# A change to a kernel

A Trainium2 kernel in raw Bass. Each change is traced through the code before it is run; then its result is given, and at the end why.

## The inputs

The reference program's inputs, by name, type and shape:

~~~text
x: float32 [16, 64, 128, 128]
L0_conv_spec_w1_r: float32 [64, 64, 16, 16]
L0_conv_spec_w1_i: float32 [64, 64, 16, 16]
L0_conv_spec_w2_r: float32 [64, 64, 16, 16]
L0_conv_spec_w2_i: float32 [64, 64, 16, 16]
L0_conv_conv_w: float32 [64, 64]
L0_conv_conv_b: float32 [64]
L0_conv_k1_base: float32 [64, 64]
L0_conv_k1_spline: float32 [64, 64, 8]
L0_conv_k1_scaler: float32 [64, 64]
L0_conv_k2_base: float32 [64, 64]
L0_conv_k2_spline: float32 [64, 64, 8]
L0_conv_k2_scaler: float32 [64, 64]
~~~

## The kernel

This version passes the check below. Parts that the changes do not touch are left out, as marked.

~~~python
from contextlib import ExitStack
import numpy as np
import concourse.bass as bass
from concourse import mybir
F32 = mybir.dt.float32
ALU = mybir.AluOpType
ACT = mybir.ActivationFunctionType
AX = mybir.AxisListType
P = 128
B, C, H, W = 16, 64, 128, 128
G = 32
CG = C // G
MODES = 16
EPS = 1e-5
ORDER, GRID = 3, 5
KNOT = 2.0 / GRID
NB = GRID + ORDER
EDGE = (NB + ORDER) * KNOT / 2
KNOTS = [(k + 0.5) * KNOT for k in range(NB // 2 + 1)]
NK = len(KNOTS)
F_SILU, F_X, F_ABS, F_CUBES, F_SQUARE, F_CUBE = 0, 1, 2, 3, 3 + 2 * NK, 4 + 2 * NK
NF = 5 + 2 * NK
NS = MODES + 1
NU = 2 * MODES + 1
CH_GRP = 8
N_GRP = C // CH_GRP
MIX_ROWS = 8
MIX_BUFS = 3
MIX_CHUNKS = 2 * MODES // MIX_ROWS
S_BANK = 8
PAIRS = B // 2
TN = 1024
TH = TN // W
TILES_PAIR = H * W // TN
TILES = PAIRS * TILES_PAIR
MM = 512
RING = 2
HH = TH // 2
# ... lines 39 to 61 left out
def build(nc, x, w1_r, w1_i, w2_r, w2_i, conv_w, conv_b, k1_base, k1_spline, k1_scaler,
          k2_base, k2_spline, k2_scaler, dft_h, dft_w, inv_h, inv_w, pick, ident, out):
    modes_dram = nc.dram_tensor("modes_scratch", [2 * MODES, 2 * B, MODES * C], F32, kind="Internal").ap()
    rows_dram = nc.dram_tensor("rows_scratch", [B, H, 2 * MODES * C], F32, kind="Internal").ap()
    with ExitStack() as keep:
        def held(name, shape):
            return keep.enter_context(nc.sbuf_tensor(name, shape, F32))
        kan_b = [held(f"kan_b{l}", [P, 1]) for l in range(2)]
# ... lines 70 to 78 left out
        x_loaded = keep.enter_context(nc.semaphore("x_loaded"))
        rows_loaded = keep.enter_context(nc.semaphore("rows_loaded"))
        inverse_rows(nc, locals())
        second_half(nc, locals())
def first_half(nc, t):
    with ExitStack() as ctx:
        def sb(name, shape):
            return ctx.enter_context(nc.sbuf_tensor(name, shape, F32))
# ... lines 87 to 91 left out
        with ExitStack() as inner:
            t["rs_signed"] = inner.enter_context(nc.sbuf_tensor("rs_signed", [P, 2, B], F32))
            t["mix_w"] = [inner.enter_context(nc.sbuf_tensor(f"mix_w{i}", [P, C, MIX_ROWS, MODES], F32))
                          for i in range(MIX_BUFS)]
            t["modes_doubled"] = [inner.enter_context(nc.semaphore(f"modes_doubled{i}")) for i in range(2)]
            t["mix_loaded"] = [inner.enter_context(nc.semaphore(f"mix_loaded{k}")) for k in range(MIX_CHUNKS)]
            statistics(nc, t)
            mix_modes(nc, t)
def load_mix_part(nc, t, k, part, o0, n_o):
    half, rows = k // (MODES // MIX_ROWS), k % (MODES // MIX_ROWS) * MIX_ROWS
    src = ((t["w1_r"], t["w1_i"]), (t["w2_r"], t["w2_i"]))[half][part]
    nc.sync.dma_start(t["mix_w"][k % MIX_BUFS][part * C:(part + 1) * C, bass.ds(o0, n_o)],
                      src[:, bass.ds(o0, n_o), rows:rows + MIX_ROWS, :]).then_inc(t["mix_loaded"][k], 16)
def place(j):
    if isinstance(j, int):
        return j // TILES_PAIR, j % TILES_PAIR, j % RING, j % 2
    return (j >> 4) & (PAIRS - 1), j & (TILES_PAIR - 1), j & (RING - 1), j & 1
def tile_in_dram(a, pair, k):
    v = a.rearrange("(p i) c (t h) w -> p (i c) t (h w)", i=2, h=TH)
    return v[bass.ds(pair, 1), :, bass.ds(k, 1), :].rearrange("p c t n -> (p c) (t n)")
def load_tile(sp, t, where):
    pair, k, slot, par = where
    x_in = t["x"].rearrange("(p i) c (t n h) w -> p t n c i (h w)", i=2, n=2, h=HH)
    rows_in = t["rows_dram"].rearrange("(p i) (t n h) (q o) -> p i t n q h o", i=2, n=2, h=HH, o=C)
    for n in range(2):
        dst = t["x_ring"][n * C:(n + 1) * C, bass.ds(slot, 1), :].rearrange("c a (i m) -> c (a i) m", i=2)
        sp.dma_start(dst, x_in[bass.ds(pair, 1), bass.ds(k, 1), n].rearrange("p t c i m -> (p t c) i m"))\
          .then_inc(t["x_loaded"], 16)
        for i in range(2):
            at = n * C + i * 2 * MODES
            dst = t["rows_t"][at:at + 2 * MODES, bass.ds(par, 1), :, :].rearrange("q a h o -> q (a h) o")
            sp.dma_start(dst, rows_in[bass.ds(pair, 1), i, bass.ds(k, 1), n].rearrange("p t q h o -> (p t q) h o"))\
              .then_inc(t["rows_loaded"], 16)
def prepare_weights(nc, t):
    conv_two, conv_bias, kan_w, inv_w_sb = t["conv_two"], t["conv_bias"], t["kan_w"], t["inv_w_sb"]
    with ExitStack() as ctx:
        def sb(name, shape):
            return ctx.enter_context(nc.sbuf_tensor(name, shape, F32))
        def sem(name):
            return ctx.enter_context(nc.semaphore(name))
        PAD = ORDER + 1
# ... lines 133 to 142 left out
        turned = [ctx.enter_context(nc.psum_tensor(f"turned{i}", [P, C], F32)) for i in range(2)]
# ... lines 144 to 149 left out
        def _(sp):
            loads = [(eye[:], t["ident"])]
            for l, (b_, s_, c_) in enumerate(((t["k1_base"], t["k1_spline"], t["k1_scaler"]),
                                              (t["k2_base"], t["k2_spline"], t["k2_scaler"]))):
                loads += [(spline[l][:], s_), (scaler[l][:], c_), (mats[l][:, F_SILU, 0, :], b_)]
            loads += [(conv_nat[:, d, :], t["conv_w"]) for d in range(2)]
            for dst, src in loads:
                sp.dma_start(dst, src).then_inc(natural_loaded, 16)
            for d in range(2):
                sp.dma_start(conv_bias[d * C:(d + 1) * C, :],
                             t["conv_b"].rearrange("(c a) -> c a", a=1)).then_inc(consts_loaded, 16)
            sp.dma_start(inv_w_sb[:], t["inv_w"]).then_inc(consts_loaded, 16)
            sp.wait_ge(natural_loaded, 16 * len(loads))
            for l in range(2):
                sp.wait_ge(bias_ready, l + 1)
                sp.dma_start(t["kan_b"][l][C:P, :], t["kan_b"][l][0:C, :]).then_inc(consts_loaded, 16)
            sp.wait_ge(consts_loaded, 80)
        n_loads = 1 + 2 * 3 + 2
        @block.vector
        def _(dve):
            links = [0]
            def link(ins):
                links[0] += 1
                ins.then_inc(worked, 1)
                dve.wait_ge(worked, links[0])
# ... lines 175 to 177 left out
            for l in range(2):
# ... lines 179 to 222 left out
                nc.vector.tensor_copy(m[:, F_ABS, :], first)
                nc.vector.tensor_reduce(t["kan_b"][l][0:C, :], zero, AX.X, ALU.add).then_inc(bias_ready, 1)
                link(nc.vector.memset(both[l][:], 0.0))
                nc.vector.tensor_copy(mats[l][:, :, 1, :], mats[l][:, :, 0, :]).then_inc(doubled, 1)
            for n, (l, f) in enumerate(jobs):
                dve.wait_ge(turn_done, n + 1)
                if l is None:
                    nc.vector.tensor_copy(conv_two[:], turned[n % 2][:]).then_inc(turn_kept, 1)
                else:
                    nc.vector.tensor_copy(kan_w[l][:, f, :], turned[n % 2][:]).then_inc(turn_kept, 1)
        @block.tensor
        def _(pe):
            pe.wait_ge(natural_loaded, 16 * n_loads)
            pe.wait_ge(doubled, 2)
            for n, (l, f) in enumerate(jobs):
                src = conv_nat[:] if l is None else mats[l][:, f, :, :]
                if n >= 2:
                    pe.wait_ge(turn_kept, n - 1)
                nc.tensor.matmul(turned[n % 2][:], src.rearrange("o d i -> o (d i)"), eye[:],
                                 start=True, stop=True).then_inc(turn_done, 1)
def forward(nc, t):
    modes, stats = t["modes"], t["stats"]
    with ExitStack() as ctx:
        def sb(name, shape):
            return ctx.enter_context(nc.sbuf_tensor(name, shape, F32))
        def sem(name):
            return ctx.enter_context(nc.semaphore(name))
        PARTS = 8
        QC = C // PARTS
# ... lines 252 to 255 left out
        along_h = [ctx.enter_context(nc.psum_tensor(f"along_h{i}", [P, CH_GRP, NU], F32)) for i in range(4)]
        along_w = [ctx.enter_context(nc.psum_tensor(f"along_w{i}", [C, S_BANK, 2, 2 * MODES], F32)) for i in range(3)]
# ... lines 258 to 265 left out
        def _(sp):
            def load(par, b):
                for q in range(PARTS):
                    src = t["x"][b].rearrange("c h w -> h c w") if isinstance(b, int) else \
                        t["x"][bass.ds(b, 1)].rearrange("a c h w -> h (a c) w")
                    sp.dma_start(img[:, par, q * QC:(q + 1) * QC, :],
                                 src[:, q * QC:(q + 1) * QC, :]).then_inc(img_loaded[par][q], 16)
            sp.dma_start(dft_h_sb[:], t["dft_h"]).then_inc(tables_loaded, 16)
            sp.dma_start(dft_w_sb[:], t["dft_w"]).then_inc(tables_loaded, 16)
            load(0, 0)
            load(1, 1)
            with sp.Fori(1, B // 2) as b2:
                for par in range(2):
                    sp.wait_ge(modes_kept, 2 * b2 + par)
                    load(par, 2 * b2 + par)
        @block.vector
        def _(dve):
            with dve.Fori(0, B // 2) as b2:
                for par in range(2):
                    b = 2 * b2 + par
                    for q in range(PARTS):
                        dve.wait_ge(img_loaded[par][q], 16 * (b2 + 1))
                        for g in range(q * QC // CG, (q + 1) * QC // CG):
                            ins = nc.vector.bn_stats(stats[:, bass.ds(b, 1), g, :],
                                                     img[:, par, CG * g:CG * (g + 1), :].rearrange("p c w -> p (c w)"))
                    dve.wait_ge(along_w_done, b + 1)
                    for i in range(3):
                        n = min(S_BANK, NS - S_BANK * i)
                        ins = nc.vector.tensor_copy(
                            modes[0:C, S_BANK * i:S_BANK * i + n, :, :, bass.ds(b, 1)].rearrange("p s g m b -> p (s g m) b"),
                            along_w[i][:, 0:n, :, :].rearrange("p s g (m b) -> p (s g m) b", b=1))
                    ins.then_inc(modes_kept, 1)
        @block.tensor
        def _(pe):
            pe.sem_inc(modes_kept, 1)
            pe.wait_ge(tables_loaded, 32)
            with pe.Fori(0, B // 2) as b2:
                for par in range(2):
                    b = 2 * b2 + par
                    for g in range(N_GRP):
                        if g % (QC // CH_GRP) == 0:
                            pe.wait_ge(img_loaded[par][g * CH_GRP // QC], 16 * (b2 + 1))
                        pe.wait_ge(freq_ready, N_GRP * b + (g + 1))
                        for c in range(CH_GRP):
                            ins = nc.tensor.matmul(along_h[g % 4][:, c, :], img[:, par, CH_GRP * g + c, :],
                                                   dft_h_sb[:], start=True, stop=True)
                        ins.then_inc(along_h_done, 1)
                    pe.wait_ge(freq_ready, N_GRP * b + (N_GRP + 4))
                    pe.wait_ge(modes_kept, b + 1)
                    for s in range(NS):
                        dst = along_w[s // S_BANK][:, s % S_BANK, :, :].rearrange("p g m -> p (g m)")
                        ins = nc.tensor.matmul(dst, freq[:, par, s, :], dft_w_sb[:, 0, :],
                                               start=True, stop=(s == 0))
                        if s > 0:
                            ins = nc.tensor.matmul(dst, freq[:, par, MODES + s, :], dft_w_sb[:, 1, :],
                                                   start=False, stop=True)
                    ins.then_inc(along_w_done, 1)
        @block.scalar
        def _(act):
            act.sem_inc(freq_ready, 4)
            with act.Fori(0, B // 2) as b2:
                for par in range(2):
                    b = 2 * b2 + par
                    for g in range(N_GRP):
                        act.wait_ge(along_h_done, N_GRP * b + (g + 1))
                        nc.scalar.activation(freq[:, par, :, CH_GRP * g:CH_GRP * (g + 1)],
                                             along_h[g % 4][:].rearrange("p c u -> p u c"),
                                             ACT.Copy).then_inc(freq_ready, 1)
def statistics(nc, t):
    modes, stats = t["modes"], t["stats"]
    conv_two, conv_bias, image_rs, pair_bias = t["conv_two"], t["conv_bias"], t["image_rs"], t["pair_bias"]
    with ExitStack() as ctx:
        def sb(name, shape):
            return ctx.enter_context(nc.sbuf_tensor(name, shape, F32))
        def sem(name):
            return ctx.enter_context(nc.semaphore(name))
# ... lines 342 to 357 left out
        ps_mean = ctx.enter_context(nc.psum_tensor("ps_mean", [P, B, G], F32))
        ps_var = ctx.enter_context(nc.psum_tensor("ps_var", [P, B, G], F32))
        ps_bias = [ctx.enter_context(nc.psum_tensor(f"ps_bias{i}", [P, PAIRS], F32)) for i in range(2)]
# ... lines 361 to 366 left out
        def _(sp):
            sp.dma_start(pick_sb[:], t["pick"]).then_inc(pick_loaded, 16)
            for k, ss in enumerate((slice(0, S_BANK), slice(S_BANK, NS))):
                for part in range(2):
                    src = modes[0:C, ss, :, part * MODES:(part + 1) * MODES, :]
                    dst = modes[C:P, ss, :, (1 - part) * MODES:(2 - part) * MODES, :]
                    sp.dma_start(dst.rearrange("p s g k b -> p (s g) (k b)"),
                                 src.rearrange("p s g k b -> p (s g) (k b)")).then_inc(t["modes_doubled"][k], 16)
                for part in range(2):
                    load_mix_part(nc, t, k, part, 0, C)
        @block.tensor
        def _(pe):
            pe.wait_ge(set_up, 2)
            for eo in range(2):
                ins = nc.tensor.matmul(ps_mean[:], avg[:], stats[:, :, :, 3 * eo + 1], start=(eo == 0), stop=(eo == 1))
            ins.then_inc(mean_done, 1)
            pe.wait_ge(dev_ready, 1)
            for eo in range(2):
                nc.tensor.matmul(ps_var[:], avg_sq[:], stats[:, :, :, 3 * eo + 2], start=(eo == 0), stop=False)
            for eo in range(2):
                ins = nc.tensor.matmul(ps_var[:], avg_sq[:], dev_sq[:, eo], start=False, stop=(eo == 1))
            ins.then_inc(var_done, 1)
            pe.wait_ge(rm_ready, 1)
            for i in range(2):
                rows = slice(i * C, (i + 1) * C)
                ins = nc.tensor.matmul(ps_bias[i][rows, :], conv_two[rows, :], pair_rm[rows, :], start=True, stop=True,
                                       tile_position=(i * C, i * C))
            ins.then_inc(bias_done, 1)
        @block.scalar
        def _(act):
            act.wait_ge(var_ready, 1)
            nc.scalar.activation(root[:], var[:], ACT.Sqrt).then_inc(root_ready, 1)
        @block.vector
        def _(dve):
            links = [0]
            def link(ins):
                links[0] += 1
                ins.then_inc(chain, 1)
                dve.wait_ge(chain, links[0])
            nc.vector.memset(avg[:], 0.5 / P).then_inc(set_up, 1)
            nc.vector.memset(avg_sq[:], 1.0 / (CG * H * W)).then_inc(set_up, 1)
            dve.wait_ge(mean_done, 1)
            link(nc.vector.tensor_copy(mean_bg[:], ps_mean[:]))
            for eo in range(2):
                link(nc.vector.tensor_tensor(dev[:, eo], stats[:, :, :, 3 * eo + 1], mean_bg[:], ALU.subtract))
            n_half = CG * W // 2
            nc.vector.scalar_tensor_tensor(out=dev_sq[:], in0=dev[:], scalar=float(n_half), in1=dev[:],
                                           op0=ALU.mult, op1=ALU.mult).then_inc(dev_ready, 1)
            def pick_own(k, src, dst):
                link(nc.vector.tensor_tensor(picked[:, k], src[:], pick_sb[:].unsqueeze(1).to_broadcast([P, B, G]),
                                             ALU.mult))
                link(nc.vector.tensor_reduce(dst[:], picked[:, k], AX.X, ALU.add))
            dve.wait_ge(pick_loaded, 16)
            pick_own(0, mean_bg, mean_c)
            dve.wait_ge(var_done, 1)
            pick_own(1, ps_var, var)
            link(nc.vector.tensor_scalar(var[:], var[:], EPS, None, ALU.add))
            dve.sem_inc(var_ready, 1)
            dve.wait_ge(root_ready, 1)
            link(nc.vector.reciprocal(quot[:], root[:]))
            link(nc.vector.tensor_tensor(quot[:], quot[:], var[:], ALU.mult))
            link(nc.vector.tensor_tensor(doubled[:], quot[:], root[:], ALU.add))
            link(nc.vector.tensor_scalar(doubled[:], doubled[:], 0.5, None, ALU.mult))
            link(nc.vector.reciprocal(rs_c[:], doubled[:]))
            for half in range(2):
                rows = slice(half * C, (half + 1) * C)
                link(nc.vector.tensor_copy(pair_mean[rows, :], mean_c[rows, half:B:2]))
                link(nc.vector.tensor_tensor(pair_rm[rows, :], rs_c[rows, half:B:2], pair_mean[rows, :], ALU.mult))
            dve.sem_inc(rm_ready, 1)
            link(nc.vector.tensor_copy(image_rs[:], rs_c[:]))
            dve.wait_ge(bias_done, 1)
            for i in range(2):
                rows = slice(i * C, (i + 1) * C)
                link(nc.vector.tensor_scalar(pair_bias[rows, :], ps_bias[i][rows, :], -1.0, conv_bias[rows, 0:1],
                                             ALU.mult, ALU.add))
            for part in range(2):
                link(nc.vector.tensor_copy(t["rs_signed"][:, part, :], rs_c[:]))
            link(nc.vector.tensor_scalar(t["rs_signed"][C:P, 0, :], rs_c[C:P, :], -1.0, None, ALU.mult))
            dve.wait_ge(t["modes_doubled"][0], 32)
            for half in range(2):
                rows = slice(half * C, (half + 1) * C)
                dc = modes[rows, 0, 0, half * MODES, :]
                link(nc.vector.scalar_tensor_tensor(out=dc, in0=mean_c[rows, :], scalar=-float(H * W), in1=dc,
                                                    op0=ALU.mult, op1=ALU.add))
def mix_modes(nc, t):
    modes, modes_dram, rs_signed = t["modes"], t["modes_dram"], t["rs_signed"]
    with ExitStack() as ctx:
        def sb(name, shape):
            return ctx.enter_context(nc.sbuf_tensor(name, shape, F32))
        def sem(name):
            return ctx.enter_context(nc.semaphore(name))
        normed = [sb(f"normed{i}", [P, MODES + 1, 2, B]) for i in range(2)]
        mixed = [sb(f"mixed{i}", [2 * B, MODES * C]) for i in range(2)]
        ps = [ctx.enter_context(nc.psum_tensor(f"mix_ps{i}", [C, 2, MM], F32)) for i in range(2)]
        cleared = sem("mix_cleared")
        normed_ready, mix_done, mix_kept = sem("normed_ready"), sem("mix_done"), sem("mix_kept")
        stored = [sem(f"mix_stored{i}") for i in range(2)]
        block = ctx.enter_context(nc.Block())
        CHUNK = MIX_ROWS // 2
        @block.vector
        def _(dve):
            nc.vector.memset(normed[0][:, MODES, :, :], 0.0).then_inc(cleared, 1)
            nc.vector.memset(normed[1][:, MODES, :, :], 0.0).then_inc(cleared, 1)
            for quarter in range(4):
                half, x0 = quarter // 2, quarter % 2 * S_BANK
                if quarter == 1:
                    dve.wait_ge(t["modes_doubled"][1], 32)
                with dve.Fori(0, S_BANK // 2) as x2:
                    for u in range(2):
                        xx = 2 * x2 + (u + x0)
                        s = xx if half == 0 else xx * -1 + MODES
                        dve.wait_ge(mix_done, xx + (MODES * half + 1))
                        nc.vector.tensor_tensor(
                            normed[u][:, 0:MODES, :, :].rearrange("p k r b -> p r k b"),
                            modes[:, bass.ds(s, 1), half, :, :].rearrange("p s (r k) b -> p (s r) k b", r=2),
                            rs_signed[:].unsqueeze(2).to_broadcast([P, 2, MODES, B]),
                            ALU.mult).then_inc(normed_ready, 1)
        @block.tensor
        def _(pe):
            pe.sem_inc(mix_done, 2)
            pe.wait_ge(cleared, 2)
            for k in range(MIX_CHUNKS):
                pe.wait_ge(t["mix_loaded"][k], 32 if k < 2 else 16 * MIX_ROWS)
                with pe.Fori(0, CHUNK) as x2:
                    for u in range(2):
                        row = 2 * x2 + u
                        pe.wait_ge(normed_ready, row + (MIX_ROWS * k + 1))
                        pe.wait_ge(mix_kept, row + (MIX_ROWS * k + 1))
                        for ky in range(MODES):
                            ins = nc.tensor.matmul(
                                ps[u][:, ky // 8, (ky % 8) * C:(ky % 8 + 1) * C],
                                normed[u][:, ky:ky + 2, :, :].rearrange("p k r b -> p (k r b)"),
                                t["mix_w"][k % MIX_BUFS][:, :, bass.ds(row, 1), ky].rearrange("p o x -> p (o x)"),
                                start=True, stop=True)
                        ins.then_inc(mix_done, 1)
        @block.scalar
        def _(act):
            act.sem_inc(mix_kept, 2)
            act.sem_inc(stored[0], 16)
            act.sem_inc(stored[1], 16)
            with act.Fori(0, MODES) as x2:
                for u in range(2):
                    act.wait_ge(mix_done, 2 * x2 + (u + 3))
                    act.wait_ge(stored[u], 16 * (x2 + 1))
                    nc.scalar.activation(mixed[u][:], ps[u][0:2 * B, :, :].rearrange("p a n -> p (a n)"),
                                         ACT.Copy).then_inc(mix_kept, 1)
        @block.sync
        def _(sp):
            for k in range(MIX_CHUNKS):
                if MIX_BUFS <= k + 2 < MIX_CHUNKS:
                    sp.wait_ge(mix_done, MIX_ROWS * k + 2)
                with sp.Fori(0, CHUNK) as x2:
                    for u in range(2):
                        n = 2 * x2 + (u + MIX_ROWS * k)
                        sp.wait_ge(mix_kept, n + 3)
                        sp.dma_start(modes_dram[bass.ds(n, 1)].rearrange("a q f -> (a q) f"),
                                     mixed[u][:]).then_inc(stored[u], 16)
                        if k + 2 < MIX_CHUNKS:
                            load_mix_part(nc, t, k + 2, u, x2 * (C // CHUNK), C // CHUNK)
            for u in range(2):
                sp.wait_ge(stored[u], 16 * (MODES + 1))
def inverse_rows(nc, t):
    modes_dram, rows_dram = t["modes_dram"], t["rows_dram"]
    with ExitStack() as ctx:
        def sb(name, shape):
            return ctx.enter_context(nc.sbuf_tensor(name, shape, F32))
        def sem(name):
            return ctx.enter_context(nc.semaphore(name))
        K = 4 * MODES
        BANKS = 2 * MODES * C // MM
# ... lines 537 to 539 left out
        ps = [[ctx.enter_context(nc.psum_tensor(f"rows_ps{u}{k}", [H, MM], F32)) for k in range(BANKS)]
# ... lines 541 to 545 left out
        rows_stored = [[sem(f"rows_stored{p}{u}") for u in range(2)] for p in range(2)]
        src = modes_dram.rearrange("k (q b) f -> (k q) b f", b=B)
        block = ctx.enter_context(nc.Block())
        @block.sync
        def _(sp):
            def load(pair, p):
                for u in range(2):
                    sp.dma_start(spec[p][u * K:(u + 1) * K, :],
                                 src[:, bass.ds(2 * pair + u, 1), :].rearrange("k b f -> k (b f)"))\
                      .then_inc(spec_loaded[p], 16)
            def store(pair, p, u):
                sp.dma_start(rows_dram[bass.ds(2 * pair + u, 1)].rearrange("a h f -> (a h) f"),
                             rows[p][u][:]).then_inc(rows_stored[p][u], 16)
            for u in range(2):
                sp.dma_start(inv_h_sb[u][u * K:(u + 1) * K], t["inv_h"]).then_inc(inv_h_loaded, 16)
            load(0, 0)
            load(1, 1)
            with sp.Fori(0, PAIRS // 2 - 1) as pair2:
                for p in range(2):
                    pair = 2 * pair2 + p
                    for u in range(2):
                        sp.wait_ge(rows_kept[u], BANKS * pair + 2 * BANKS)
                        store(pair, p, u)
                    load(pair + 2, p)
            for u in range(2):
                sp.wait_ge(rows_stored[0][u], 32)
            load_tile(sp, t, place(0))
            for pair in range(PAIRS - 2, PAIRS):
                for u in range(2):
                    sp.wait_ge(rows_kept[u], BANKS * (pair + 2))
                    store(pair, pair % 2, u)
                if pair == PAIRS - 2:
                    sp.wait_ge(t["x_loaded"], 32)
                    sp.wait_ge(t["rows_loaded"], 64)
                    load_tile(sp, t, place(1))
            for p in range(2):
                for u in range(2):
                    sp.wait_ge(rows_stored[p][u], 16 * (PAIRS // 2 + 1))
        @block.tensor
        def _(pe):
            pe.wait_ge(inv_h_loaded, 32)
            pe.wait_ge(inv_h_zero, 2)
            with pe.Fori(0, PAIRS // 2) as pair2:
                for p in range(2):
                    pair = 2 * pair2 + p
                    pe.wait_ge(spec_loaded[p], 32 * (pair2 + 1))
                    for k in range(BANKS):
                        for u in range(2):
                            pe.wait_ge(rows_kept[u], BANKS * pair + (k + 1))
                            part, cols = k // (BANKS // 2), k % (BANKS // 2) * MM
                            nc.tensor.matmul(ps[u][k][:], inv_h_sb[u][:, part, :], spec[p][:, cols:cols + MM],
                                             start=True, stop=True).then_inc(rows_done[u], 1)
        def keep(eng, u, copy):
            eng.sem_inc(rows_kept[u], BANKS)
            for p in range(2):
                eng.sem_inc(rows_stored[p][u], 16)
            with eng.Fori(0, PAIRS // 2) as pair2:
                for p in range(2):
                    eng.wait_ge(rows_stored[p][u], 16 * (pair2 + 1))
                    for k in range(BANKS):
                        eng.wait_ge(rows_done[u], 2 * BANKS * pair2 + (BANKS * p + k + 1))
                        copy(rows[p][u][:, k * MM:(k + 1) * MM], ps[u][k][:]).then_inc(rows_kept[u], 1)
        @block.scalar
        def _(act):
            keep(act, 0, lambda dst, src_: nc.scalar.activation(dst, src_, ACT.Copy))
        @block.vector
        def _(dve):
            for u in range(2):
                other = slice((1 - u) * K, (2 - u) * K)
                nc.vector.memset(inv_h_sb[u][other], 0.0).then_inc(inv_h_zero, 1)
            keep(dve, 1, nc.vector.tensor_copy)
def second_half(nc, t):
    x, out, kan_w, kan_b, conv_two, inv_w_sb, image_rs, pair_bias = (
        t[n] for n in ("x", "out", "kan_w", "kan_b", "conv_two", "inv_w_sb", "image_rs", "pair_bias"))
    x_ring, rows, x_loaded, rows_loaded = (t[n] for n in ("x_ring", "rows_t", "x_loaded", "rows_loaded"))
    with ExitStack() as ctx:
        def sb(name, shape):
            return ctx.enter_context(nc.sbuf_tensor(name, shape, F32))
        def ps(name):
            return ctx.enter_context(nc.psum_tensor(name, [P, TN], F32))
        def sem(name):
            return ctx.enter_context(nc.semaphore(name))
        consts = [sb(f"consts{p}", [P, 1]) for p in range(2)]
        conv_t = [sb(f"conv_t{p}", [P, P]) for p in range(2)]
        X = [sb(f"X{l}", [P, TN]) for l in range(2)]
        S = [sb(f"S{l}", [P, TN]) for l in range(2)]
        clipped = [sb(f"clipped{l}", [P, TN]) for l in range(2)]
        size = [sb(f"size{l}", [P, TN]) for l in range(2)]
        square = [sb(f"square{l}", [P, TN]) for l in range(2)]
        offset = [[sb(f"offset{l}{q}", [P, TN]) for q in range(NK)] for l in range(2)]
        cube = [[sb(f"cube{q}{side}", [P, TN]) for side in "rl"] for q in range(NK)]
        inner_cube = sb("inner_cube", [P, TN])
        act_out = sb("act_out", [P, TN])
        knot = [sb(f"knot{q}", [P, 1]) for q in range(NK)]
        y_ps, l2_ps = ps("y_ps"), ps("l2_ps")
        l1_ps = [ps("l1_ps0"), ps("l1_ps1")]
        out_stored = sem("out_stored")
        consts_ready, conv_ready, knots_ready = sem("consts_ready"), sem("conv_ready"), sem("knots_ready")
        y_done = sem("y_done")
        X_ready = [sem("X0_ready"), sem("X1_ready")]
        S_ready = [sem("S0_ready"), sem("S1_ready")]
        clip_ready = [sem("clip0_ready"), sem("clip1_ready")]
        size_ready = [sem("size0_ready"), sem("size1_ready")]
        offset_ready = [sem("offset0_ready"), sem("offset1_ready")]
        square_ready = [sem("square0_ready"), sem("square1_ready")]
        cube_ready = [sem("cube0_ready"), sem("cube1_ready")]
        used = [sem("used0"), sem("used1")]
        USES = NK + 1
        gelu_ready = sem("gelu_ready")
        x_added = sem("x_added")
        seen, seen_by_sp, seen_by_pool = sem("seen"), sem("seen_by_sp"), sem("seen_by_pool")
        first, last = -1, TILES - 1
        LOOP0, LOOP1 = 2, TILES - 4
        assert (LOOP1 - LOOP0) % 2 == 0
        def steps(eng, body):
            for i in range(first, LOOP0):
                body(i, i)
            with eng.Fori(0, (LOOP1 - LOOP0) // 2) as turn:
                for u in range(2):
                    body(2 * turn + (LOOP0 + u), LOOP0 + u)
            for i in range(LOOP1, last + 1):
                body(i, i)
        def work(i, like):
            return [(0, i + 1, like + 1)] * (like < last) + [(1, i, like)] * (like >= 0)
        def following(i, like, layer):
            if layer == 0 and like >= 0:
                return 1, i, like, False
            if layer == 0:
                return 0, i + 2, like + 2, True
            if like + 2 <= last:
                return 0, i + 2, like + 2, False
            if like + 1 <= last:
                return 1, i + 1, like + 1, True
            return None
        def tile_of(ring, j):
            slot = j % RING if isinstance(j, int) else j & (RING - 1)
            return ring[:, slot, :] if isinstance(slot, int) else ring[:, bass.ds(slot, 1), :].rearrange("p a n -> p (a n)")
        block = ctx.enter_context(nc.Block())
        @block.sync
        def _(sp):
            def store(where):
                sp.dma_start(tile_in_dram(out, *where[:2]), act_out[:]).then_inc(out_stored, 16)
            AHEAD = 4
            for j in range(2, AHEAD):
                sp.wait_ge(y_done, j)
                load_tile(sp, t, place(j))
            with sp.Fori(AHEAD, TILES) as j:
                loaded, stored = place(j), place(j - AHEAD)
                sp.wait_ge(y_done, j)
                sp.sem_inc(seen_by_sp, 1)
                load_tile(sp, t, loaded)
                sp.wait_ge(x_added, 16 * (j - (AHEAD - 1)))
                store(stored)
            for j in range(TILES - AHEAD, TILES):
                sp.wait_ge(x_added, 16 * (j + 1))
                store(place(j))
            sp.wait_ge(out_stored, 16 * TILES)
        @block.gpsimd
        def _(pool):
            with pool.Fori(0, TILES) as j:
                pool.wait_ge(gelu_ready, j + 1)
                pool.sem_inc(seen_by_pool, 1)
                pool.dma_start(act_out[:], tile_in_dram(x, *place(j)[:2]), accum_op=ALU.add).then_inc(x_added, 16)
        @block.vector
        def _(dve):
            def prepare(j, par, like):
                pair = j // TILES_PAIR if isinstance(j, int) else (j >> 4) & (PAIRS - 1)
                if like >= 2:
                    dve.wait_ge(y_done, j - 1)
                    dve.wait_ge(S_ready[0], j - 1)
                nc.vector.tensor_copy(consts[par][:], pair_bias[:, bass.ds(pair, 1)]).then_inc(consts_ready, 1)
                for i in range(2):
                    nc.vector.tensor_scalar(conv_t[par][:, i * C:(i + 1) * C], conv_two[:],
                                            image_rs[:, bass.ds(2 * pair + i, 1)], None, ALU.mult).then_inc(conv_ready, 1)
            def clip(layer, tile, like):
                dve.wait_ge(X_ready[layer], tile + 1)
                if like >= 1:
                    dve.wait_ge(used[layer], USES * tile - (USES - 1))
                    dve.wait_ge(cube_ready[layer], (2 * NK + 1) * tile)
                nc.vector.tensor_scalar(clipped[layer][:], X[layer][:], -EDGE, EDGE,
                                        ALU.max, ALU.min).then_inc(clip_ready[layer], 1)
            def cubes(layer, tile, like, q):
                dve.wait_ge(offset_ready[layer], NK * tile + (q + 1))
                before = (1, tile - 2, like - 2) if layer == 0 else (0, tile + 1, like + 1)
                if like == 1 and layer == 0:
                    before = (0, tile - 1, like - 1)
                if like == last and layer == 1:
                    before = (1, tile - 1, like - 1)
                if before[2] >= 0:
                    dve.wait_ge(used[before[0]], USES * before[1] + (q + 1))
                for side, (a, op) in enumerate(((KNOTS[q], ALU.max), (-KNOTS[q], ALU.min))):
                    nc.vector.scalar_tensor_tensor(out=cube[q][side][:], in0=clipped[layer][:], scalar=a,
                                                   in1=offset[layer][q][:], op0=op,
                                                   op1=ALU.mult).then_inc(cube_ready[layer], 1)
                return before
            def cube_of_x(layer, tile, like, before):
                dve.wait_ge(square_ready[layer], tile + 1)
                if before[2] >= 0:
                    dve.wait_ge(used[before[0]], USES * before[1] + USES)
                nc.vector.tensor_tensor(inner_cube[:], clipped[layer][:], square[layer][:],
                                        ALU.mult).then_inc(cube_ready[layer], 1)
            def step(i, like):
                for layer, tile, like_ in work(i, like):
                    after = following(i, like, layer)
                    for q in range(NK):
                        before = cubes(layer, tile, like_, q)
                        if q == 1 and after and not after[3]:
                            clip(*after[:3])
                        if q == 2 and layer == 0 and like + 3 <= last:
                            prepare(i + 3, (like + 3) % 2, like + 3)
                    cube_of_x(layer, tile, like_, before)
                    if after and after[3]:
                        clip(*after[:3])
            for j in range(2):
                prepare(j, j, j)
            for q in range(NK):
                nc.vector.memset(knot[q][:], -KNOTS[q]).then_inc(knots_ready, 1)
            clip(0, 0, 0)
            steps(dve, step)
        @block.scalar
        def _(act):
            def take(layer, tile, par, like):
                if layer == 0:
                    act.wait_ge(y_done, tile + 1)
                    act.wait_ge(consts_ready, tile + 1)
                    src, bias = y_ps, consts[par][:, 0:1]
                else:
                    act.wait_ge(used[0], USES * tile + USES)
                    src, bias = l1_ps[par], kan_b[0][:, 0:1]
                if like >= 1:
                    act.wait_ge(clip_ready[layer], tile)
                nc.scalar.activation(X[layer][:], src[:], ACT.Identity, bias=bias).then_inc(X_ready[layer], 1)
                if like >= 1:
                    act.wait_ge(used[layer], USES * tile - (USES - 1))
                nc.scalar.activation(S[layer][:], src[:], ACT.Silu, bias=bias).then_inc(S_ready[layer], 1)
            def squares(layer, tile, like):
                act.wait_ge(clip_ready[layer], tile + 1)
                nc.scalar.activation(size[layer][:], clipped[layer][:], ACT.Abs).then_inc(size_ready[layer], 1)
                act.wait_ge(size_ready[layer], tile + 1)
                for q in range(NK):
                    nc.scalar.activation(offset[layer][q][:], size[layer][:], ACT.Square,
                                         bias=knot[q][:, 0:1]).then_inc(offset_ready[layer], 1)
                if like >= 1:
                    act.wait_ge(used[layer], USES * tile)
                nc.scalar.activation(square[layer][:], size[layer][:], ACT.Square).then_inc(square_ready[layer], 1)
            def gelu(j, like):
                act.wait_ge(used[1], USES * j + USES)
                if like >= 1:
                    act.wait_ge(out_stored, 16 * j)
                nc.scalar.activation(act_out[:], l2_ps[:], ACT.Gelu, bias=kan_b[1][:, 0:1]).then_inc(gelu_ready, 1)
            def step(i, like):
                for layer, tile, like_ in work(i, like):
                    after = following(i, like, layer)
                    if after:
                        take(after[0], after[1], after[2] % 2, after[2])
                    if layer == 0 and like >= 1:
                        gelu(i - 1, like - 1)
                    if after:
                        squares(*after[:3])
                if like == last:
                    gelu(last - 1, last - 1)
                    gelu(last, last)
            act.wait_ge(knots_ready, NK)
            take(0, 0, 0, 0)
            squares(0, 0, 0)
            steps(act, step)
        @block.tensor
        def _(pe):
            def y(j, par, like):
                pe.wait_ge(x_loaded, 32 * (j + 1))
                pe.wait_ge(rows_loaded, 64 * (j + 1))
                pe.wait_ge(conv_ready, 2 * (j + 1))
                if not isinstance(j, int) or j > 0:
                    pe.wait_ge(S_ready[0], j)
                pe.sem_inc(seen, 1)
                src = tile_of(x_ring, j)
                for n in range(2):
                    for i in range(2):
                        half, image = slice(n * C, (n + 1) * C), slice(i * C, (i + 1) * C)
                        nc.tensor.matmul(y_ps[image, n * MM:(n + 1) * MM], conv_t[par][half, image],
                                         src[half, i * MM:(i + 1) * MM], start=True, stop=False, skip_group_check=True,
                                         tile_position=(n * C, i * C))
                for h in range(HH):
                    for n in range(2):
                        for i in range(2):
                            half, image = slice(n * C, (n + 1) * C), slice(i * C, (i + 1) * C)
                            at = n * MM + h * W
                            ins = nc.tensor.matmul(y_ps[image, at:at + W], rows[half, par, h, :], inv_w_sb[half, i, :],
                                                   start=False, stop=(h == HH - 1), skip_group_check=True,
                                                   tile_position=(n * C, i * C))
                ins.then_inc(y_done, 1)
            def product(dst, layer, f, src):
                pe.sem_inc(seen, 1)
                for n in range(TN // MM):
                    for r in range(2):
                        rows_, cols = slice(r * C, (r + 1) * C), slice(n * C, (n + 1) * C)
                        ins = nc.tensor.matmul(dst[cols, r * MM:(r + 1) * MM], kan_w[layer][rows_, f, :],
                                               src[rows_, n * MM:(n + 1) * MM], start=(f == 0), stop=(f == NF - 1),
                                               tile_position=(r * C, n * C))
                return ins
            def step(i, like):
                if like + 2 <= last:
                    y(i + 2, like % 2, like)
                for layer, tile, like_ in work(i, like):
                    dst = l1_ps[like_ % 2] if layer == 0 else l2_ps
                    pe.wait_ge(S_ready[layer], tile + 1)
                    if layer == 0 and like_ >= 2:
                        pe.wait_ge(S_ready[1], tile - 1)
                    if layer == 1 and like_ >= 1:
                        pe.wait_ge(gelu_ready, tile)
                    product(dst, layer, F_SILU, S[layer])
                    pe.wait_ge(size_ready[layer], tile + 1)
                    product(dst, layer, F_X, clipped[layer])
                    product(dst, layer, F_ABS, size[layer])
                    for q in range(NK):
                        for side in range(2):
                            pe.wait_ge(cube_ready[layer], (2 * NK + 1) * tile + (2 * q + side + 1))
                            ins = product(dst, layer, F_CUBES + 2 * q + side, cube[q][side])
                        ins.then_inc(used[layer], 1)
                    pe.wait_ge(square_ready[layer], tile + 1)
                    product(dst, layer, F_SQUARE, square[layer])
                    pe.wait_ge(cube_ready[layer], (2 * NK + 1) * tile + (2 * NK + 1))
                    product(dst, layer, F_CUBE, inner_cube).then_inc(used[layer], 1)
            y(0, 0, -2)
            steps(pe, step)
_INS = ["x", "spec_w1_r", "spec_w1_i", "spec_w2_r", "spec_w2_i", "conv_w", "conv_b", "k1_base", "k1_spline",
        "k1_scaler", "k2_base", "k2_spline", "k2_scaler"]
def kernel(**inputs):
    import numpy as _np
    import concourse.bacc as _bacc
    from concourse import mybir as _mybir
    from concourse.bass_utils import run_bass_kernel_spmd as _run
    nc = _bacc.Bacc("TRN2", target_bir_lowering=False, num_devices=1)
    arrays, args = {}, []
    for name in _INS:
        a = _np.ascontiguousarray(inputs[name if name == "x" else f"L0_conv_{name}"])
        arrays[f"in_{name}_dram"] = a
        args.append(nc.dram_tensor(f"in_{name}_dram", a.shape, _mybir.dt.from_np(a.dtype), kind="ExternalInput").ap())
    for name, a in tables().items():
        arrays[f"{name}_dram"] = a
        args.append(nc.dram_tensor(f"{name}_dram", a.shape, _mybir.dt.from_np(a.dtype), kind="ExternalInput").ap())
    out = nc.dram_tensor("out_0_dram", (B, C, H, W), _mybir.dt.float32, kind="ExternalOutput").ap()
# ... lines 888 to 891 left out
~~~

## The check

Each version is built for the chip and then run in the instruction-level simulator with its race detector on. The run must end, and the outputs must be finite and agree with the reference within bounds. A version can fail by a data race, a semaphore race, a deadlock, NaN or inf, wrong values, a read of memory that it has not written, or a refusal by the build. The simulator fills memory that was never written with NaN and refuses most reads of bytes that still belong to an earlier tile.

## Change 1, to the kernel above

~~~diff
--- before.py
+++ after.py
@@ -635,11 +635,11 @@
         offset = [[sb(f"offset{l}{q}", [P, TN]) for q in range(NK)] for l in range(2)]
         cube = [[sb(f"cube{q}{side}", [P, TN]) for side in "rl"] for q in range(NK)]
         inner_cube = sb("inner_cube", [P, TN])
-        act_out = sb("act_out", [P, TN])
+        act_out = sb("act_out", [P, 2, TN])
         knot = [sb(f"knot{q}", [P, 1]) for q in range(NK)]
-        y_ps, l2_ps = ps("y_ps"), ps("l2_ps")
-        l1_ps = [ps("l1_ps0"), ps("l1_ps1")]
-        out_stored = sem("out_stored")
+        y_ps, l1_ps = ps("y_ps"), ps("l1_ps")
+        l2_ps = [ps("l2_ps0"), ps("l2_ps1")]
+        out_stored = [sem("out_stored0"), sem("out_stored1")]
         consts_ready, conv_ready, knots_ready = sem("consts_ready"), sem("conv_ready"), sem("knots_ready")
         y_done = sem("y_done")
         X_ready = [sem("X0_ready"), sem("X1_ready")]
@@ -652,7 +652,7 @@
         used = [sem("used0"), sem("used1")]
         USES = NK + 1
         gelu_ready = sem("gelu_ready")
-        x_added = sem("x_added")
+        x_added = [sem("x_added0"), sem("x_added1")]
         seen, seen_by_sp, seen_by_pool = sem("seen"), sem("seen_by_sp"), sem("seen_by_pool")
         first, last = -1, TILES - 1
         LOOP0, LOOP1 = 2, TILES - 4
@@ -683,29 +683,35 @@
         block = ctx.enter_context(nc.Block())
         @block.sync
         def _(sp):
-            def store(where):
-                sp.dma_start(tile_in_dram(out, *where[:2]), act_out[:]).then_inc(out_stored, 16)
+            def store(j, where, par):
+                sp.wait_ge(x_added[par], 8 * (j - par) + 16)
+                sp.sem_inc(seen_by_sp, 1)
+                sp.dma_start(tile_in_dram(out, *where[:2]), act_out[:, par, :]).then_inc(out_stored[par], 16)
             AHEAD = 4
             for j in range(2, AHEAD):
                 sp.wait_ge(y_done, j)
                 load_tile(sp, t, place(j))
-            with sp.Fori(AHEAD, TILES) as j:
-                loaded, stored = place(j), place(j - AHEAD)
-                sp.wait_ge(y_done, j)
-                sp.sem_inc(seen_by_sp, 1)
-                load_tile(sp, t, loaded)
-                sp.wait_ge(x_added, 16 * (j - (AHEAD - 1)))
-                store(stored)
+            with sp.Fori(AHEAD // 2, TILES // 2) as turn:
+                for par in range(2):
+                    j = 2 * turn + par
+                    loaded, stored = place(j), place(j - AHEAD)
+                    sp.wait_ge(y_done, j)
+                    sp.sem_inc(seen_by_sp, 1)
+                    load_tile(sp, t, loaded)
+                    store(j - AHEAD, stored, par)
             for j in range(TILES - AHEAD, TILES):
-                sp.wait_ge(x_added, 16 * (j + 1))
-                store(place(j))
-            sp.wait_ge(out_stored, 16 * TILES)
+                store(j, place(j), j % 2)
+            for par in range(2):
+                sp.wait_ge(out_stored[par], 8 * TILES)
         @block.gpsimd
         def _(pool):
-            with pool.Fori(0, TILES) as j:
-                pool.wait_ge(gelu_ready, j + 1)
-                pool.sem_inc(seen_by_pool, 1)
-                pool.dma_start(act_out[:], tile_in_dram(x, *place(j)[:2]), accum_op=ALU.add).then_inc(x_added, 16)
+            with pool.Fori(0, TILES // 2) as turn:
+                for par in range(2):
+                    j = 2 * turn + par
+                    pool.wait_ge(gelu_ready, j + 1)
+                    pool.sem_inc(seen_by_pool, 1)
+                    pool.dma_start(act_out[:, par, :], tile_in_dram(x, *place(j)[:2]),
+                                   accum_op=ALU.add).then_inc(x_added[par], 16)
         @block.vector
         def _(dve):
             def prepare(j, par, like):
@@ -771,7 +777,7 @@
                     src, bias = y_ps, consts[par][:, 0:1]
                 else:
                     act.wait_ge(used[0], USES * tile + USES)
-                    src, bias = l1_ps[par], kan_b[0][:, 0:1]
+                    src, bias = l1_ps, kan_b[0][:, 0:1]
                 if like >= 1:
                     act.wait_ge(clip_ready[layer], tile)
                 nc.scalar.activation(X[layer][:], src[:], ACT.Identity, bias=bias).then_inc(X_ready[layer], 1)
@@ -790,15 +796,17 @@
                 nc.scalar.activation(square[layer][:], size[layer][:], ACT.Square).then_inc(square_ready[layer], 1)
             def gelu(j, like):
                 act.wait_ge(used[1], USES * j + USES)
-                if like >= 1:
-                    act.wait_ge(out_stored, 16 * j)
-                nc.scalar.activation(act_out[:], l2_ps[:], ACT.Gelu, bias=kan_b[1][:, 0:1]).then_inc(gelu_ready, 1)
+                if like >= 2:
+                    act.wait_ge(out_stored[like % 2], 8 * (j - like % 2))
+                nc.scalar.activation(act_out[:, like % 2, :], l2_ps[like % 2][:], ACT.Gelu,
+                                     bias=kan_b[1][:, 0:1]).then_inc(gelu_ready, 1)
             def step(i, like):
                 for layer, tile, like_ in work(i, like):
                     after = following(i, like, layer)
                     if after:
                         take(after[0], after[1], after[2] % 2, after[2])
-                    if layer == 0 and like >= 1:
+                    if layer == 0 and like >= 2 and like % 2 == 0:
+                        gelu(i - 2, like - 2)
                         gelu(i - 1, like - 1)
                     if after:
                         squares(*after[:3])
@@ -847,12 +855,12 @@
                 if like + 2 <= last:
                     y(i + 2, like % 2, like)
                 for layer, tile, like_ in work(i, like):
-                    dst = l1_ps[like_ % 2] if layer == 0 else l2_ps
+                    dst = l1_ps if layer == 0 else l2_ps[like_ % 2]
                     pe.wait_ge(S_ready[layer], tile + 1)
-                    if layer == 0 and like_ >= 2:
-                        pe.wait_ge(S_ready[1], tile - 1)
-                    if layer == 1 and like_ >= 1:
-                        pe.wait_ge(gelu_ready, tile)
+                    if layer == 0 and like_ >= 1:
+                        pe.wait_ge(S_ready[1], tile)
+                    if layer == 1 and like_ >= 2:
+                        pe.wait_ge(gelu_ready, tile - 1)
                     product(dst, layer, F_SILU, S[layer])
                     pe.wait_ge(size_ready[layer], tile + 1)
                     product(dst, layer, F_X, clipped[layer])
~~~

### Trace

**Step 1. The diff by hunk.**
- Allocations: `act_out` becomes `[P, 2, TN]`. `l1_ps` becomes one PSUM tensor and `l2_ps` two. `out_stored` and `x_added` become pairs.
- sync: `store(j, where, par)` waits on `x_added[par]` and increments `out_stored[par]`. The loop runs over `turn` with two parities, and the final waits change.
- gpsimd: the loop is unrolled by two, with one half of `act_out` per parity.
- `take`: the source for layer 1 is `l1_ps`.
- `gelu`: the wait is guarded by `like >= 2`, with halves of `act_out` and `l2_ps` chosen by `like % 2`.
- ACT `step`: two gelus together on even `like`.
- PE `step`: `dst` is swapped, layer 0 waits `S_ready[1]` at `tile`, and layer 1 waits `gelu_ready` at `tile - 1`.

**Step 2. Space.** PSUM held `y_ps`, `l2_ps` and two `l1_ps` tensors at 4 KiB each, 16 KiB in all. It now holds `y_ps`, `l1_ps` and two `l2_ps`, again 16 KiB. SBUF grows by 4 KiB per partition. With NK = 5 the `[P, TN]` tensors of this phase come to about 132 KiB, and the printed held tensors are small beside the roughly 208 KiB usable. No refusal is seen here.

**Step 3. sync and gpsimd counts.** TILES = 128. For j = 2t + par, `8 * (j - par) + 16` is 16t + 16, which is t + 1 adds of that parity. The first store is j = 0, value 16; the last is j = 127, par 1, value 1024, which is 64 × 16. The loop runs `turn` 2 to 63, so j is 4 to 127 as before, and stores 0 to 123; the tail stores 124 to 127. The final wait of 8 × 128 = 1024 is 64 stores per parity. The counts agree.

**Step 4. Single `l1_ps`.** Can PE's layer 0 product for tile 1 overwrite `l1_ps` before ACT has read tile 0? PE waits `S_ready[1] >= 1`. `take(1, 0)` reads `l1_ps` for X and then for S, and the S activation increments on completion. ACT is strict FIFO, so the X read is over too. Tile 3 waits for 3, which is takes 0 to 2. Closed by `pe.wait_ge(S_ready[1], tile)`.

Does that wait close a cycle? PE step 0, tile 1, needs `take(1, 0)`. That take needs `used[0]` for tile 0, finished in PE step -1. In step 2, tile 3 needs `take(1, 2)`, which needs `used[0]` of tile 2 from PE step 1, and the first `used[1]` of tile 1, also step 1. No cycle.

**Step 5. Two `l2_ps` with gelus in pairs.** The calls are: `like` 2 gives gelu 0 and 1; loop trips with i = 2·turn + 2 give i-2 and i-1; `like` 124 gives 122 and 123; `like` 126 gives 124 and 125; `like == last` gives 126 and 127. Every tile appears once and in order.

PE's layer 1 for tile 2 waits `gelu_ready >= 1`, and for tile 3 waits for 2. Both gelus come in ACT step 2, before `squares(1, 2)`, and need `used[1]` of tiles 0 and 1, complete by PE step 1. In the loop PE's `like_` is 2 or 3, so its guard holds on every trip. The bank reuse is ordered and no deadlock appears.

**Step 6. sync against gelu pairing.** y(i+2) needs load i+2, which follows store i-3 on sync. For i = 5 that is store 2, from gelu(2) in ACT step 4. For i = 4 it is store 1, from gelu(1) in ACT step 2. Both gelus come at an earlier step than the y that depends on them, so sync closes no cycle.

**Step 7. Reuse of `act_out`.** Does gelu(2) wait until store 0 has read `act_out[:, 0, :]`? The guard is `if like >= 2: act.wait_ge(out_stored[like % 2], ...)`. The `like` passed matters.

In `steps` the loop body is `body(2 * turn + (LOOP0 + u), LOOP0 + u)`, so `like` is 2 or 3 on every trip, whatever `turn` is. The pair is called only for `like` 2, as `gelu(i - 2, like - 2)` and `gelu(i - 1, like - 1)`. Inside `gelu`, `like` is then 0 and 1 on every trip. The guard is a Python test at trace time, so the loop's instructions hold no wait on `out_stored`.

By trips: turn 0, i = 2, tiles 0 and 1, rightly no wait. Turn 1, i = 4, tiles 2 and 3, no wait, though 16 was needed on each semaphore. A middle trip, turn 30, i = 62, tiles 60 and 61, no wait. The last trip, turn 60, i = 122, tiles 120 and 121, no wait. Only the tail has it: `like` 124 calls gelu(122, 122) with a wait of 976. The old code passed `like - 1`, which was 1 or 2 in the loop, against `like >= 1`, so it did wait.

**Step 8. Does another chain order the pair?** gelu(2) runs in ACT step 4, after `take(1, 4)`, which waits `used[0]` of tile 4 from PE step 3. That step began with y(5), which waited for load 5. Sync issues load 5 after store 0, and store 0 is issued after `x_added[0] >= 16`. So the pool's add into tile 0's half is complete before gelu(2).

Store 0 itself is only known to be *issued*. Its completion goes to `out_stored[0]`, which neither ACT nor anything upstream of it awaits inside the loop. Load 5 comes later on the same queue. The Trainium skill, on DMA engines, says that within one queue of one SDMA engine a later descriptor's completion implies that earlier ones have finished reading. It adds that nothing orders DMAs across the 16 engines, and that the ordering a kernel author has is the completion semaphore. Per-queue read order is thus a thin substitute: no semaphore here covers store 0's read of `act_out[:, 0, :]` before ACT writes that half again.

**Step 9. Remaining places.** The parity is right inside the loop, since the tile and the passed `like` are both even or both odd. `x_added[0]` gets its second add only after gelu(2), which step 8 puts after the first add; no mixed count appears there. The DMA operands `act_out[:, par, :]` stay contiguous per partition.

**Step 10. Weighing.** The counts, the PSUM swap and the space hold. The fault is the reuse wait dropped from every loop trip by `like - 2` and `like - 1` against `like >= 2`. It is present from turn 1 on every schedule: ACT's write of gelu(2) and sync's store of tile 0 touch the same bytes with no semaphore between them. Late timing might leave the values right, but the race detector should report the pair first. The forecast is a data race on `act_out`.

Verdict before the run: it fails with a data race (chance of passing: 6 in 100).

### Result

The version failed with a data race.

~~~text
RaceCondition: Single-core race (core 0)
WRITE(act_out) without proper synchronization with prior op READ(act_out) that updates out_stored1 to 16, but this WRITE only waited on out_stored1 >= 0. The prior op is SDMA packets on HWDGE queue of SP (qSPDynamicHW) engines 0,1,2,3,4,5,6,7,8,9,10,11,12,13,14,15 (#272 on engine 0).
Prior Instruction I-3292 :  SP DMACopy out=[dt.float32@out_0_dram_set:R[SP_tmp_3290][[16384, 128], [1, 1024]], R64[SP_bcreg1_lo:SP_bcreg1_hi]] in=[dt.float32@act_out_set+1024:[[2048, 128], [1, 1024]], R64[SP_bcreg1_lo:SP_bcreg1_hi]] queue=qSPDynamicHW mode=Copy oob_is_err=True cce_op=AluOpType.bypass single_packet=False ant_dge_precooked=True  update:S[out_stored1]+=16
Current Instruction I-4118 : ACT Activation wait:S[used1]>=R[Activation_tmp_4115] out=[dt.float32@act_out_set+1024:[[2048, 128], [1, 1024]]] in=[dt.float32@l2_ps1_set:[[1024, 128], [1, 1024]], dt.float32@kan_b1_set:[[1, 128], [1, 1]], 1, 0] func=ActivationFunctionType.Gelu  update:S[gelu_ready]++1
~~~

## Trying a fix

Step 7 found this: `if like >= 2:` emits no wait in the loop. The SP store I-3292 reads `act_out` at +1024, updating `out_stored1` to 16; Gelu I-4118, writing there, only had `out_stored1 >= 0`. Every loop gelu needs its parity's wait, which is harmlessly 0 on turn 0.

~~~diff
--- before.py
+++ after.py
@@ -797,6 +797,5 @@
             def gelu(j, like):
                 act.wait_ge(used[1], USES * j + USES)
-                if like >= 2:
-                    act.wait_ge(out_stored[like % 2], 8 * (j - like % 2))
+                act.wait_ge(out_stored[like % 2], 8 * (j - like % 2))
                 nc.scalar.activation(act_out[:, like % 2, :], l2_ps[like % 2][:], ACT.Gelu,
                                      bias=kan_b[1][:, 0:1]).then_inc(gelu_ready, 1)
~~~

In the loop both waits become 16 * turn, the stores of that parity before the tile. In step i the later gelu needs store i-3, which sync issues after y(i), from PE step i-2, so no cycle appears. The next increment of each pair follows this gelu, so counts do not mix. The risks are a wait for zero in the first trip and a second race hidden by this one; both look small. Chance of passing: 88 in 100.

The patched version passed the check.

The run confirms that the wait on `out_stored[like % 2]` in every gelu ends the race, and that a wait for 0 in turn 0 passes; the patched version was not run on a chip. The patch cures the fault. Each loop gelu after turn 0 now waits for the whole earlier store of its half, though only that store's read has to be over, and both doubled buffers stay. The try's "Every loop gelu needs its parity's wait" says too much: turn 0 needs none, and half 0 may already be covered, as shown below. The printed lines show no other place to mend.

## Why change 1 failed

The rule is the Trainium skill's, on DMA engines: the ordering a kernel author has is a DMA's completion semaphore at its full count. Before the change, the loop's gelus passed their trace-time guard, so each waited for the previous tile's store before it rewrote the single `act_out`. With the change no loop gelu waits for a store, so a chip could store overwritten data; this was not run.

The trace in hindsight. The forecast before the first run was right. Step 7 decided it: the guard sees 0 and 1 on every loop trip.

Step 10 misnames the pair: "ACT's write of gelu(2) and sync's store of tile 0 touch the same bytes with no semaphore between them". The message names half 1, tile 1's store against, by the count, a loop gelu of which gelu(3) is the earliest. Step 8 followed only half 0, where load 5, awaited by y(5), stands behind store 0 on one queue; the checker likely accepted that order. Its closing "no semaphore here covers store 0's read" is too strong: within one ring a later packet's write comes after an earlier packet's read, so load 5's semaphores cover store 0's read on each ring that both use. Half 1 has no such chain, since gelu(3) does not depend on load 6.

Step 9 tested only `x_added[0]`; the pool's add into half 1 lacked the same order before gelu(3). The patched version supplies it, because store 1 waits for that add and gelu(3) waits for store 1.

Step 2's space judgement rests on left-out allocations. The results settle that the build accepted the kernel.

To carry over. When a loop is traced with a stand-in index such as `like`, and a change alters the offset with which it reaches a trace-time guard, or the guard's bound, evaluate the guard with the stand-in values of the loop body: a wait needed on later trips may never be emitted. Check each half of a doubled buffer separately, since another chain may cover one and not the other.
